# A change to a kernel

A Trainium2 kernel in raw Bass. Each change is traced through the code before it is run; then its result is given, and at the end why.

## The inputs

From the reference program:

~~~python
kernel_name = 'mk_gnn_ffn_d4_gnn_r8_af9ec4'
~~~

The reference program's inputs, by name, type and shape:

~~~text
x: float32 [384, 512]
src: int32 [6144]
dst: int32 [6144]
L0_gnn_Wv: float32 [512, 512]
L0_gnn_bv: float32 [512]
L0_gnn_Ww: float32 [1024, 1024]
L0_gnn_bw: float32 [1024]
L0_gnn_Wa: float32 [128, 1]
L0_gnn_ba: float32 [1]
L0_gnn_gamma: float32 [512]
L0_gnn_beta: float32 [512]
L1_gnn_W0: float32 [512, 512]
L1_gnn_b0: float32 [512]
L1_gnn_W1: float32 [512, 512]
L1_gnn_b1: float32 [512]
L1_gnn_W2: float32 [512, 512]
L1_gnn_b2: float32 [512]
L1_gnn_gn_weight: float32 [512]
L1_gnn_gn_bias: float32 [512]
L1_gnn_gn_mean_scale: float32 [512]
L1_ffn_w_up: float32 [256, 512]
L1_ffn_w_down: float32 [512, 256]
L2_gnn_W: float32 [512, 512]
L2_gnn_b: float32 [512]
L2_ffn_w_gating: float32 [512, 6]
L2_ffn_gamma: float32 [512]
L2_ffn_w1: float32 [6, 512, 256]
L2_ffn_w2: float32 [6, 256, 512]
L3_gnn_W_self: float32 [512, 512]
L3_gnn_W_neigh: float32 [512, 512]
L3_gnn_bias: float32 [512]
L3_gnn_gamma: float32 [512]
L3_gnn_beta: float32 [512]
L3_ffn_gate_w: float32 [64, 512]
L3_ffn_gate_b: float32 [64]
L3_ffn_w1: float32 [64, 512, 256]
L3_ffn_w3: float32 [64, 512, 256]
L3_ffn_w2: float32 [64, 256, 512]
~~~

## The kernel

This version passes the check below. Parts that the changes do not touch are left out, as marked.

~~~python
from contextlib import ExitStack
import concourse.bass as bass
from concourse import mybir
N = 384
D = 512
E = 6144
P = 128
NT = N // P
KD = D // P
ET = E // P
H = 8
HD = D // H
HW = 2 * HD
HV = HD + 1
F1 = 256
E2, F2 = 6, 256
E3, F3 = 64, 256
# ... lines 18 to 20 left out
EPS = 1e-5
NEG = -3.0e38
NEG_FLOOR = -1.0e37
# ... lines 24 to 34 stand in the diff
NOV = 8
OVER = 32
NTILE = E3 // 2 + NOV // 4
# ... lines 38 to 52 left out
AX = mybir.AxisListType.X
def build(nc, a, out):
    ctx = ExitStack()
    with ctx:
# ... lines 57 to 59 left out
        def S(name):
            if name not in sems:
                sems[name] = ctx.enter_context(nc.semaphore(name))
            return sems[name]
        tab_src = nc.dram_tensor("tab_src", (N, ROW), f32, kind="Internal").ap()
        tab_dst = nc.dram_tensor("tab_dst", (N, ROW), f32, kind="Internal").ap()
        score = nc.dram_tensor("score", (N * N, H), f32, kind="Internal").ap()
        tok_tab = nc.dram_tensor("tok_tab", (TOK, D), f32, kind="Internal").ap()
        slot_tab = nc.dram_tensor("slot_tab", (N * E3, 4), i32, kind="Internal").ap()
        pick_out = nc.dram_tensor("pick_out", (N * K3, D), f32, kind="Internal").ap()
        with nc.sbuf_tensor("R1", [P, 18432], f32) as R1:
# ... lines 71 to 73 left out
        with nc.sbuf_tensor("R2", [P, 18688], f32) as R2:
# ... lines 75 to 78 left out
        WK = R1[:, 15360:18432]
# ... lines 80 to 88 left out
        identb = sb("identb", P, bf16)
# ... lines 90 to 93 left out
        iota_h = sb("iota_h", N, f16)
# ... lines 95 to 107 left out
        xT = xT_s[:, :].rearrange("p (k n) -> p k n", k=KD)
        cnt = cnt_s[:, :].rearrange("p (t n) -> p t n", t=NT)
        cntI = cntI_s[:, :].rearrange("p (t n) -> p t n", t=NT)
        src_i, dst_i, row_i = (e_i[:, j * ET:(j + 1) * ET] for j in range(3))
        src_f, dst_f, key_f, dup_f = (e_f[:, j * ET:(j + 1) * ET] for j in range(4))
        src_h, dst_h = e_h[:, 0:ET], e_h[:, ET:2 * ET]
        w_e3 = w_e[:, :].rearrange("p (t h) -> p t h", h=H)
        rec4 = rec[:, :].rearrange("p (t k c) -> p t k c", t=NT, k=K3)
        def r1(o, n, **kw):
            return R1[:, o:o + n]
        Ww = r1(0, 8192).rearrange("p (c n) -> p c n", c=8)
        Wv = r1(8192, 2048).rearrange("p (k n) -> p k n", k=KD)
# ... lines 120 to 127 stand in the diff
        mtf = [r1(3072 * j, 3072) for j in range(NT)]
        half_max = R2[:, 1024:2560]
        pT = [xT_s[:, 512 * j:512 * j + 512] for j in range(3)] + [r1(10240 + 512 * j, 512) for j in range(15)]
        wbuf = [r1(3072 * j, 3072) for j in range(5)] + [R2[:, 7680 + 3072 * j:10752 + 3072 * j] for j in range(3)] + [own[:, 0:3072] for own in late]
        w13 = [w[:, 0:2048].rearrange("p (k n) -> p k n", k=KD) for w in wbuf]
        w2e = [w[:, 2048:3072].rearrange("p (c n) -> p c n", c=2) for w in wbuf]
        L1W = R2[:, 0:6144].rearrange("p (l k n) -> p l k n", l=3, k=KD)
        F2W2 = R2[:, 0:6144].rearrange("p (e c n) -> p e c n", e=E2, c=2)
        F2W1 = R2[:, 6144:12288].rearrange("p (e k n) -> p e k n", e=E2, k=KD)
        L2W = R2[:, 12288:14336].rearrange("p (k n) -> p k n", k=KD)
# ... lines 138 to 141 left out
        V = [R2[:, o:o + H * HV].rearrange("p (h c) -> p h c", c=HV) for o in (B0, B0 + H * HV, B0 + 5120)]
        wu = R2[:, B0 + 1536:B0 + 2560]
        wd = R2[:, B0 + 2560:B0 + 3584]
        bvr = R2[:, B0 + 3584:B0 + 4096]
        g0r = R2[:, B0 + 4096:B0 + 4608]
        b0r = R2[:, B0 + 4608:B0 + 5120]
        bwr = R2[:, B0 + 5120:B0 + 6144]
        oh = R2[:, 0:768].bitcast(bf16).rearrange("p (b s n) -> p b s n", b=2, s=2)
        war = R2[:, 768:896]
        bar = R2[:, 896:897]
# ... lines 152 to 162 left out
        hmid = [R2[:, 3584 + F3 * j:3584 + F3 * j + F3] for j in range(2)]
# ... lines 164 to 183 left out
        tok_w4 = tok_w[:, :].rearrange("p (t e c) -> p t e c", t=NT, e=E3)
# ... lines 185 to 204 left out
        pb = [ctx.enter_context(nc.psum_tensor(f"bank{j}", [P, 512], f32)) for j in range(8)]
        pbh = [b[:, :].bitcast(bf16) for b in pb]
# ... lines 207 to 215 left out
        def V_(name, n):
            if name not in small:
                small[name] = sm[:, used[0]:used[0] + n]
                used[0] += n
                assert used[0] <= 1536
            return small[name]
# ... lines 222 to 224 left out
        def rest(eng, one_expert, before=None, after=None):
# ... lines 226 to 237 left out
        def _(sp):
            sp.dma_start(x3, xin.rearrange(tiles, p=P)).then_inc(S("x_loaded"), 16)
            sp.dma_start(src_i, srcd.rearrange("(p t) -> p t", p=P)).then_inc(S("edges_loaded"), 16)
            sp.dma_start(dst_i, dstd.rearrange("(p t) -> p t", p=P)).then_inc(S("edges_loaded"), 16)
            ww = a["L0_Ww"].rearrange("(c p) n -> p c n", p=P)
            for row, name in ((war, "L0_Wa"), (bar, "L0_ba")):
# ... lines 244 to 246 left out
            sp.dma_start(bwr, a["L0_bw"].partition_broadcast(P)).then_inc(S("Ww_loaded_dst"), 16)
            for t in range(NT):
                sp.wait_ge(S("src_rows_ready"), 2 * t + 2)
# ... lines 250 to 256 stand in the diff
                sp.dma_start(row, a[name].partition_broadcast(P)).then_inc(S("Wv_loaded"), 16)
            sp.dma_start(wu.rearrange("p (k n) -> p k n", k=KD), a["L1_wu"].rearrange(chunks, p=P)).then_inc(S("bit_w_loaded"), 16)
            sp.dma_start(wd.rearrange("p (k n) -> p k n", k=2), a["L1_wd"].rearrange(chunks, p=P)).then_inc(S("bit_w_loaded"), 16)
            sp.wait_ge(S("consts_ready"), 1)
            spare = tok_tab[0:2 * P, :].rearrange("(p c) (j d) -> p c j d", c=2, d=P)[:, 1]
            sp.dma_start(spare, ident[:, None, :].to_broadcast([P, D // P, P])).then_inc(S("tokens_stored"), 16)
# ... lines 263 to 266 left out
            sp.wait_ge(S("V_ready"), NT)
            for j in range(2):
                sp.wait_ge(S(f"scores_stored{j}"), 8 * ET)
            own = score[0:N * P, :].rearrange("(p n) h -> p n h", p=P)
            sp.dma_start(mt[0][:, 0:N // 2], own[:, 0:N // 2]).then_inc(S("half_back"), 16)
            sp.dma_start(mt[0][:, N // 2:N], own[:, N // 2:N]).then_inc(S("read_back0"), 16)
            for i in range(1, NT):
                sp.dma_start(mt[i], score[N * P * i:N * P * (i + 1), :].rearrange("(p n) h -> p n h", p=P)).then_inc(S(f"read_back{i}"), 16)
            for j, name in enumerate(("L2_b", "L3_bias", "L3_gamma", "L3_beta")):
                sp.dma_start(rows[:, D * j:D * j + D], a[name].partition_broadcast(P)).then_inc(S("rows_loaded"), 16)
# ... lines 277 to 297 left out
            for t in range(NT):
                sp.wait_ge(S("xn_ready"), nth("8", t + 1))
                own = tok_tab[0:2 * P, :].rearrange("(p c) d -> p c d", c=2)[:, 0, :] if t == 0 else tok_tab[P + P * t:2 * P + P * t, :]
                sp.dma_start(own, xn3[:, t]).then_inc(S("tokens_stored"), 16)
# ... lines 302 to 311 left out
            for e in range(E3, E3 + NOV):
                over_e = sp.value_load(over_id[0:1, e - E3:e - E3 + 1], min_val=0, max_val=E3 - 1)
                sp.wait_ge(S("y_psum"), tile_of(e - NWB) + 1)
                sp.dma_start(wbuf[e % NWB], a["L3_w"][bass.ds(over_e, 1)].rearrange("e p n -> p (e n)")).then_inc(S(f"expert_w{e % NWB}"), 16)
            def load_rest(sp, s, e, nth_):
                sp.wait_ge(S("rest_turn"), nth_)
                sp.dma_start(rest_rec[:, :], slot_tab.rearrange("(s p e) c -> s p e c", s=NT, p=P)[s, :, bass.ds(e, 1), :]).then_inc(S("rest_loaded"), 16)
                sp.dma_start(wbuf[0], a["L3_w"][bass.ds(e, 1)].rearrange("e p n -> p (e n)")).then_inc(S("rest_loaded"), 16)
# ... lines 320 to 325 left out
        def _(pool):
            done = [0]
            def step(ins):
# ... lines 329 to 358 left out
            step(pool.memset(V_("zero", 1), 0.0))
            step(pool.memset(V_("minus_round", 1), -ROUND))
            step(pool.memset(V_("plus_round", 1), ROUND))
            step(pool.iota(rec4[:, 0, :, 0], pattern=[[0, K3]], base=0, channel_multiplier=2))
            step(pool.iota(rec4[:, 1:NT, :, 0], pattern=[[P, NT - 1], [0, K3]], base=2 * P, channel_multiplier=1))
            pool.iota(rec4[:, :, :, 1], pattern=[[P * K3, NT], [1, K3]], base=0, channel_multiplier=K3).then_inc(S("consts_ready"), 1)
            pool.memset(ga[NGF - 1], NEG).then_inc(S("no_token_ready"), 1)
            pool.wait_ge(S("no_token_ready"), 5)
            fill = score.rearrange("n h -> (n h)").rearrange("(q p c) -> q p c", p=P, c=1024)
            for q in range(9):
# ... lines 369 to 386 stand in the diff
                pool.wait_ge(S("w_ready"), t + 1)
                if t >= 2:
                    pool.wait_ge(S(f"scores_stored{t % 2}"), 16 * (t // 2))
                pool.indirect_dma_start(out=score[:, :], out_offset=bass.IndirectOffsetOnAxis(ap=row_i[:, t:t + 1], axis=0),
                                        in_=w_e3[:, t, :], in_offset=None, bounds_check=N * N - 1,
                                        oob_is_err=False).then_inc(S(f"scores_stored{t % 2}"), 16)
            for t in range(NEARLY):
                gather_src(t)
            pool.wait_ge(S("dst_rows_stored"), 16 * NT)
            for t in range(4):
# ... lines 397 to 411 stand in the diff
            pool.wait_ge(S("tokens_stored"), 16 * (NT + 1))
            def gather_tokens(i):
# ... lines 414 to 420 left out
                pool.indirect_dma_start(out=xg[j], out_offset=None, in_=tok_tab[:, :],
                                        in_offset=bass.IndirectOffsetOnAxis(ap=slot_tok[:, i:i + 1], axis=0),
# ... lines 423 to 439 left out
            def move_rest(pool, s, e, nth_):
                pool.wait_ge(S("rest_loaded"), nth_ * 32)
                hold(0)
                pool.indirect_dma_start(out=xg[0], out_offset=None, in_=tok_tab[:, :],
                                        in_offset=bass.IndirectOffsetOnAxis(ap=rest_rec[:, 0:1], axis=0),
                                        bounds_check=TOK - 1, oob_is_err=False).then_inc(S("rest_gathered"), 16)
                pool.wait_ge(S("rest_combined"), nth_)
# ... lines 447 to 449 left out
        def _(pe):
# ... lines 451 to 455 left out
            def project(t, bank, lhsT, rhs, cols_=slice(0, 512), chunks_=range(KD)):
                for k in chunks_:
                    last = pe.matmul(pb[bank][:, cols_], lhsT[:, k, P * t:P * t + P], rhs[:, k, :],
                                     start=(k == chunks_[0]), stop=(k == chunks_[-1]))
                return last
# ... lines 461 to 474 left out
            for t in range(NT):
# ... lines 476 to 478 left out
                for half in range(2):
                    if t:
                        pe.wait_ge(S("src_half_ready"), 2 * (t - 1) + half + 1)
                    project(t, 3 + half, xT, Ww[:, 0:4, D * half:D * half + D]).then_inc(S("src_rows_psum"), 1)
                    if t == 0:
                        if half == 0:
                            pe.wait_ge(S("edge_idx_ready"), 1)
                        keys(half)
            pe.wait_ge(S("Ww_loaded_dst"), 32)
            for t in range(NT):
                for half in range(2):
                    if t:
                        pe.wait_ge(S("dst_half_ready"), 2 * (t - 1) + half + 1)
# ... lines 492 to 511 stand in the diff
            for t in range(NT):
                for s in range(NT):
# ... lines 514 to 520 stand in the diff
                pe.wait_ge(S("shifted_ready"), NT * i + c + 1)
                for half in range(2):
                    u = 2 * (NT * i + c) + half
                    if u >= 2:
                        pe.wait_ge(S("probs_ready"), u - 1)
                    for j in range(4):
                        last = pe.transpose(pb[u % 2][:, P * j:P * j + P], mt[i][:, P * c:P * c + P, 4 * half + j], ident[:, :])
                    last.then_inc(S("scoresT_psum"), 1)
            def attend(i, c):
                pe.wait_ge(S("probs_ready"), 2 * (NT * i + c) + 2)
                if i == NT - 1 and c == 0:
                    pe.wait_ge(S("half_sc_ready"), 1)
# ... lines 533 to 547 left out
            for l in range(3):
                pe.wait_ge(S(f"L1W{l}_loaded"), 16)
                if l == 0:
                    for t in range(NT):
                        pe.wait_ge(S("xT_ready"), nth("3", t + 1))
                        project(t, 3 + t, xT, L1W[:, l]).then_inc(S("hw_psum"), 1)
# ... lines 554 to 606 left out
            for t in range(NT):
                pe.wait_ge(S("xT_ready"), nth("5", t + 1))
                project(t, 3 + t, xT, L2W).then_inc(S("graph5_psum"), 1)
# ... lines 610 to 703 left out
            def find_slots(i):
# ... lines 705 to 710 left out
                for e, part in parts(i):
                    for t in range(NT):
                        own = tok_w4[:, t, e, :] if e < E3 else over_tw4[:, t, e - E3, :]
# ... lines 714 to 751 left out
            def down(i):
# ... lines 753 to 755 left out
                else:
                    pe.wait_ge(S("place_used"), 1)
# ... lines 758 to 770 left out
            def combine(i):
                pe.wait_ge(S("spread_ready"), i + 1)
                pe.wait_ge(S("y_low_ready"), i + 1)
                for t in range(NT):
                    for c in range(2):
                        last = pe.matmul(pb[t][:, :], spread[i % NSM][:, P * t:P * t + P], y_part[i % 2][c], start=(i == 0 and c == 0), stop=False, skip_group_check=True)
# ... lines 777 to 779 left out
            find_part(1, 0, 1, F3).then_inc(S("slots_psum"), 1)
            pick_first_tokens()
            pe.wait_ge(S("slot_onehot"), 4 * NT)
            pe.wait_ge(S("early_codes"), 2)
# ... lines 784 to 790 stand in the diff
            find_part(2, 1, 4, F3 + 8).then_inc(S("slots_psum"), 1)
            transpose_tokens(1)
            find_slots(3)
# ... lines 794 to 809 left out
            def multiply_rest(pe, s, e, nth_):
                pe.wait_ge(S("rest_gathered"), nth_ * 16)
                for k in range(KD):
                    last = pe.transpose(pb[3][:, P * k:P * k + P], xg[0][:, P * k:P * k + P], ident[:, :])
                last.then_inc(S("rest_psum"), 1)
                pe.wait_ge(S("rest_evacuated"), nth_ * 4 - 3)
# ... lines 816 to 822 stand in the diff
                pe.wait_ge(S("rest_evacuated"), nth_ * 4 - 1)
                for c in range(2):
# ... lines 825 to 831 stand in the diff
            rest(pe, multiply_rest)
        @block.scalar
        def _(act_):
            def copy_T(norm, t):
                act_.wait_ge(S("xT_psum"), nth(norm, t + 1))
                act_.activation(xT[:, :, P * t:P * t + P], pb[t][:, :].rearrange("p (k n) -> p k n", k=KD), ACT.Copy).then_inc(S("xT_ready"), 1)
# ... lines 838 to 848 left out
            def row_root(t):
                roots((V_("rstd", 3)[:, t:t + 1], V_("mv", 6)[:, 2 * t + 1:2 * t + 2], LN_EPS))
# ... lines 851 to 855 left out
                copy_T("1", t)
            for t in range(NT):
# ... lines 858 to 864 stand in the diff
                    act_.activation(own, own, ACT.Copy, accum_out=w_e3[:, t, h:h + 1]).then_inc(S("heads_summed"), 1)
            for u in range(2 * NT * NT):
# ... lines 867 to 870 left out
                act_.activation(ye[:, t], ye[:, t], ACT.Exp).then_inc(S("yexp_ready"), 1)
            dv = V_("dis", 3), V_("dinv", 3), dinv_bc[:, :]
# ... lines 873 to 879 stand in the diff
            for t in range(NT):
                copy_T("3", t)
            for l in range(3):
                act_.wait_ge(S("hw_psum"), NT * l + 2)
                act_.activation(xws[:, 1, :], pb[4][:, :], ACT.Copy, scale=V_("dinv", 3)[:, 1:2]).then_inc(S("hw1_ready"), 1)
# ... lines 885 to 894 left out
            def take_convolved(t):
                act_.wait_ge(S("h_out_psum"), t + 1)
                act_.activation(x3[:, t, :], pb[3 + t][:, :], ACT.Copy).then_inc(S("x_ready"), 1)
# ... lines 898 to 911 left out
            for t in range(NT):
                act_.activation(xws[:, t, :], b2r, ACT.Copy, scale=V_("dis", 3)[:, t:t + 1]).then_inc(S("bias5_ready"), 1)
# ... lines 914 to 961 left out
            act_.activation(xeT[0], pb[3][:, :].rearrange("p (k n) -> p k n", k=KD), ACT.Copy).then_inc(S("xeT_ready"), 1)
            def copy_hT(i):
# ... lines 964 to 966 left out
                act_.activation(hT[i % 2], pb[6][:, 0:F3].rearrange("p (c n) -> p c n", c=2), ACT.Copy).then_inc(S("hT8_ready"), 1)
# ... lines 968 to 995 left out
        def _(dve):
            issued = [0]
            def go(ins):
                issued[0] += 1
                return ins.then_inc(S("dve_step"), 1)
# ... lines 1001 to 1005 left out
            def bc(ap, shape):
                return ap.to_broadcast(shape)
            ts, tt, stt = dve.tensor_scalar, dve.tensor_tensor, dve.scalar_tensor_tensor
            st = V_("st", 18).rearrange("p (t c) -> p t c", t=NT)
            mv = V_("mv", 6).rearrange("p (t c) -> p t c", t=NT)
            rstd = V_("rstd", 3)
# ... lines 1012 to 1024 left out
            def add_norm(scr):
                def add(t):
                    settle_but(0)
                    stt(x3[:, t, :], scr[:, t, :], rstd[:, t:t + 1], x3[:, t, :], ALU.mult, ALU.add).then_inc(S("x_ready"), 1)
                return add
            def layernorm(src, dst, norm=None, produce=None, produced=None, part=slice(0, D)):
# ... lines 1031 to 1041 left out
                for step in range(NT + 1):
                    t = step - 1
                    if step < NT:
                        dve.wait_ge(S("root_ready"), first_root + step + 1)
# ... lines 1046 to 1061 left out
            def tile_norm(dst, src, t):
                dve.wait_ge(S("root_ready"), asked[0])
                one(dve.reciprocal(rstd[:, t:t + 1], rstd[:, t:t + 1]))
                ts(dst[:, t, :], src[:, t, :], mv[:, t, 0:1], rstd[:, t:t + 1], ALU.subtract, ALU.mult).then_inc(S("xn_ready"), 1)
# ... lines 1066 to 1079 left out
            dve.engine_nop().then_inc(S("edge_idx_ready"), 1)
            dve.wait_ge(S("rows0_loaded"), 32)
            waL, waR = V_("waL", P), V_("waR", P)
# ... lines 1083 to 1085 left out
            heads = "p (h c) -> p h c"
            waL3 = bc(waL[:, None, :], [P, H // 2, P])
            def linear_part(row, half, ready, bias=None):
                own, o = lsc[:, D * half:D * half + D].rearrange(heads, h=H // 2), 2 * D + H // 2 * half
                share = row[:, o:o + H // 2]
                one(tt(own, row[:, D * half:D * half + D].rearrange(heads, h=H // 2), waL3, ALU.mult))
                if bias is None:
                    ins = dve.tensor_reduce(share, own, AX, ALU.add)
                else:
                    one(dve.tensor_reduce(share, own, AX, ALU.add))
                    ins = ts(share, share, bias, None, ALU.add)
                ins.then_inc(ready, 1)
            dup_scr, dup0_f = dup_s, V_("dup0_f", ET // 4)
            def seek_duplicates(g):
# ... lines 1100 to 1107 left out
                if g:
                    go(stt(dup_scr[:, P:2 * P], pb[7 - g % 2][:, 3 * P:4 * P], key_f[:, t:t + 1], ones,
                           ALU.is_equal, ALU.mult, accum_out=dup0_f[:, g:g + 1]))
# ... lines 1111 to 1113 left out
                stt(row_i[:, t:t + 4], dup_f[:, t:t + 4], 262144.0, key_f[:, t:t + 4], ALU.mult, ALU.add).then_inc(S("dup_used"), 1)
                dve.wait_ge(S("dup_used"), g + 1)
            for t in range(NT):
                for half in range(2):
                    dve.wait_ge(S("src_half_ready"), 2 * t + half + 1)
                    linear_part(ab[t], half, S("src_rows_ready"))
# ... lines 1120 to 1164 stand in the diff
            dve.wait_ge(S("onehot_used"), ET)
            for s in range(NT):
                go(dve.tensor_copy(cnt[:, s, :], pb[s][:, 0:N]))
# ... lines 1168 to 1170 left out
            go(dve.tensor_reduce(outdeg, cnt, AX, ALU.add))
# ... lines 1172 to 1174 left out
            settle()
            dve.engine_nop().then_inc(S("cnt_ready"), 1)
            for t in range(NT):
# ... lines 1178 to 1185 stand in the diff
                m = nmax[:, H * i:H * i + H]
                if i == 0:
                    dve.wait_ge(S("half_back"), 16)
# ... lines 1189 to 1198 left out
                for c in range(NT):
                    part = mt[i][:, P * c:P * c + P, :]
                    tt(part, part, bc(m[:, None, :], [P, P, H]), ALU.add).then_inc(S("shifted_ready"), 1)
# ... lines 1202 to 1211 left out
            ts(half_sc[:, 2:4], wsc, -0.5, None, ALU.mult).then_inc(S("half_sc_ready"), 1)
# ... lines 1213 to 1215 left out
            def take_attended(t):
                dve.wait_ge(S("attended_psum"), t + 1)
                own = [pb[2 + 2 * t + j][:, 0:4 * HV].rearrange("p (h c) -> p h c", c=HV) for j in range(2)]
# ... lines 1219 to 1250 left out
            go(stt(first, xn3[:, :, 64:112], 0.5, bc(fall48[:, None, :], [P, NT, 48]), ALU.is_gt, ALU.mult))
            go(ts(mark, xn3[:, :, 0], 0.5, None, ALU.is_gt))
            go(ts(flags[:, :, 1:3], xn3[:, :, 39:41], 0.5, None, ALU.is_gt))
            go(ts(V_("rstd_1", 3), rstd, 1.0, None, ALU.add))
# ... lines 1255 to 1261 stand in the diff
            idx_i = V_("idx_i", 9).bitcast(i32)
            go(ts(idx_i, far, -1.0, 16.0, ALU.mult, ALU.add))
            go(tt(shr, shr, both, ALU.subtract))
# ... lines 1265 to 1309 left out
            def shift(l, k):
                dve.wait_ge(S("relu_ready"), KD * l + k + 1)
                stt(nshift[:, k:k + 1], gsum[:, k:k + 1], -1.0 / N, bcol[5][:, k:k + 1], ALU.mult, ALU.mult).then_inc(S("shift_ready"), 1)
            def graph_norm(l, k):
# ... lines 1314 to 1318 left out
                ts(xT[:, k, :], gT[:, k, :], m, add, ALU.mult, ALU.add).then_inc(S("hT_ready"), 1)
            one(dve.reciprocal(dinv_bc[:, :], dinv_bc[:, :]))
            def quantise_weights(j, w):
# ... lines 1322 to 1325 left out
                dve.engine_nop().then_inc(S("wq_ready"), 1)
# ... lines 1327 to 1473 left out
            other, own = bc(g3[:, :, None, :], [P, NT, G3, G3]), bc(g3[:, :, :, None], [P, NT, G3, G3])
# ... lines 1475 to 1497 left out
            def onehots(i):
                if i >= NOH:
                    dve.wait_ge(S("slots_psum"), i - NOH + 1)
                for e, part in parts(i):
                    for t in range(NT):
                        if e < E3:
                            ts(slot_oh[i % NOH][:, t, part], iota_h[:, 1:CAP + 1], place1[:, t, e:e + 1], None, ALU.is_equal).then_inc(S("slot_onehot"), 1)
                        else:
                            ts(slot_oh[i % NOH][:, t, part], iota_h[:, CAP + 1:CAP + OVER + 1], over_place3[:, t, e - E3:e - E3 + 1], None, ALU.is_equal).then_inc(S("slot_onehot"), 1)
            def take_slots(i):
# ... lines 1508 to 1511 left out
                dve.tensor_reduce(slot_f[:, 2 * i + 1:2 * i + 2], v[:, 1:4], AX, ALU.add).then_inc(S("slot_ready"), 1)
# ... lines 1513 to 1517 left out
            def gate_hidden(i):
# ... lines 1519 to 1521 left out
                tt(hmid[i % 2], act[i % 2], pb[4 + i % 2][:, F3:2 * F3], ALU.mult).then_inc(S("hmid_ready"), 1)
            def spread_slots(i):
# ... lines 1524 to 1526 left out
                ts(spread[i % NSM], iota_m[:, :], slot_f[:, 2 * i:2 * i + 1], None, ALU.is_equal).then_inc(S("spread_ready"), 1)
            def split_result(i):
                dve.wait_ge(S("y_high_ready"), i + 1)
                stt(y_part[i % 2][1], pb[7][:, :], slot_f[:, 2 * i + 1:2 * i + 2], y_part[i % 2][0].bitcast(f32), ALU.mult, ALU.subtract).then_inc(S("y_low_ready"), 1)
# ... lines 1531 to 1566 left out
            def take_code(i):
                dve.wait_ge(S("slots_psum"), i)
                ts(slot_tok[:, i:i + 1], pb[6][:, F3:F3 + 1], float(TOK), None, ALU.add).then_inc(S("early_codes"), 1)
                dve.tensor_copy(slot_f[:, 2 * i:2 * i + 1], pb[6][:, F3:F3 + 1]).then_inc(S("early_codes"), 1)
            onehots(1)
            for e, part in parts(0):
                for t in range(NT):
                    ts(first_oh[:, t, part], iota_h[:, 1:CAP + 1], place1[:, t, e:e + 1], None, ALU.is_equal).then_inc(S("first_onehot"), 1)
            take_code(1)
            onehots(2)
            dve.tensor_copy(load_s[:, :], pb[7][:, E3 * NT:E3 * NT + E3]).then_inc(S("place_used"), 1)
            dve.wait_ge(S("place_used"), 1)
            one(tt(WK[:, 1088:1280], WK[:, 1088:1280], WK[:, 0:192], ALU.mult))
            wsum = V_("wsum", 3)
            one(dve.tensor_reduce(wsum, selw, AX, ALU.add))
# ... lines 1582 to 1585 left out
            take_code(2)
            part3 = "p (t e) -> p t e"
            w_left = WK[:, 1952:2144].rearrange(part3, t=NT)
# ... lines 1589 to 1595 stand in the diff
            go(dve.tensor_copy(idx8f, smi[:, 0:24]))
            dve.wait_ge(S("first_onehot"), 2 * NT)
            dve.tensor_copy(slot_oh[0], first_oh).then_inc(S("slot_onehot"), 2 * NT)
            onehots(3)
            dve.wait_ge(S("slots_psum"), 3)
            dve.tensor_copy(slot_f[:, 0:1], pb[6][:, F3:F3 + 1]).then_inc(S("slot_ready"), 1)
            dve.tensor_reduce(slot_f[:, 1:2], pb[6][:, F3 + 1:F3 + 4], AX, ALU.add).then_inc(S("slot_ready"), 2)
            dve.tensor_reduce(slot_f[:, 3:4], pb[6][:, F3 + 4:F3 + 7], AX, ALU.add).then_inc(S("slot_ready"), 3)
            dve.tensor_reduce(slot_f[:, 5:6], pb[6][:, F3 + 8:F3 + 11], AX, ALU.add).then_inc(S("slot_ready"), 3)
# ... lines 1605 to 1623 left out
            def find_picks():
# ... lines 1625 to 1636 left out
                for t in range(NT):
                    for k in range(K3):
                        c = K3 * t + k
                        go(stt(scr8[:, k, :], iota64[:, :], idx8f[:, c:c + 1], place[:, t, :], ALU.is_equal, ALU.mult, accum_out=pick_row_f[:, c:c + 1]))
                        go(stt(mine[:, k, :], iota64[:, :], idx8f[:, c:c + 1], selw[:, t, :], ALU.is_equal, ALU.mult, accum_out=recf[:, t, k, 2:3]))
# ... lines 1642 to 1644 left out
            def gate_rest(dve, s, e, nth_):
                dve.wait_ge(S("rest_loaded"), nth_ * 32)
                dve.tensor_copy(rest_tok, rest_rec[:, 0:1]).then_inc(S("rest_named"), 1)
                dve.wait_ge(S("rest_named"), 2 * nth_ - 1)
                ts(rest_code, rest_tok, -float(TOK), None, ALU.add).then_inc(S("rest_named"), 1)
# ... lines 1650 to 1656 stand in the diff
                tt(x3[:, t, :], x3[:, t, :], pb[t][:, :], ALU.add).then_inc(S("x_ready"), 1)
def kernel(x, src, dst, **w):
    import numpy as np
# ... lines 1660 to 1684 left out
    ins = {k: nc.dram_tensor(k, v.shape, mybir.dt.from_np(v.dtype), kind="ExternalInput").ap() for k, v in arrays.items()}
# ... lines 1686 to 1689 left out
~~~

## The check

Each version is built for the chip and then run in the instruction-level simulator with its race detector on. The run must end, and the outputs must be finite and agree with the reference within bounds. A version can fail by a data race, a semaphore race, a deadlock, NaN or inf, wrong values, a read of memory that it has not written, or a refusal by the build. The simulator fills memory that was never written with NaN and refuses most reads of bytes that still belong to an earlier tile.

## Change 1, to the kernel above

~~~diff
--- before.py
+++ after.py
@@ -24,11 +24,14 @@
 ROUND = 1.5 * 2.0 ** 23
 SLOPE = 0.01
 ROW = 2 * D + H
-NGF = 18
-NEARLY = 16
+NGF = 15
+NEARLY = 13
+BY_PE = tuple(range(7, ET, 8))
+BY_DMA = tuple(t for t in range(ET) if t not in BY_PE)
+NDMA = len(BY_DMA)
+LEAD = 6
 DUP_TABLE, DUP_EARLY = 2, 5
 NGD = 6
-V_FROM = 4
 NWB = 11
 TOK = 512
 CAP = 64
@@ -120,8 +123,10 @@
         dup_s = R2[:, 1024:1536].bitcast(bf16)
         prod = [R2[:, 1536:2560], r1(ROW * NGD, 1024)]
         lsc = prod[0]
-        ab = [R2[:, 2560 + ROW * j:2560 + ROW * j + ROW] for j in range(NT)]
-        ga = [r1(10240 + ROW * j, ROW) for j in range(7)] + [R2[:, 12288 + ROW * j:12288 + ROW * j + ROW] for j in range(6)]
+        ab = [R2[:, 2560 + ROW * j:2560 + ROW * j + ROW] for j in range(NT)] + [R2[:, 15384 + ROW * j:15384 + ROW * j + ROW] for j in range(NT)]
+        oh_pe = R2[:, 5656:6040].bitcast(bf16).rearrange("p (s n) -> p s n", s=2)
+        nodes_oh = r1(17464, 768).rearrange("p (s t e) -> p s t e", s=2, t=NT)
+        ga = [r1(10240 + ROW * j, ROW) for j in range(7)] + [R2[:, 12288 + ROW * j:12288 + ROW * j + ROW] for j in range(3)]
         ga += [late[0][:, ROW * j:ROW * j + ROW] for j in range(3)] + [late[1][:, ROW * j:ROW * j + ROW] for j in range(2)]
         gd = [r1(ROW * j, ROW) for j in range(NGD)]
         mt = [r1(3072 * j, 3072).rearrange("p (n h) -> p n h", h=H) for j in range(NT)]
@@ -250,7 +255,7 @@
                 sp.dma_start(tab_src[P * t:P * t + P, :], ab[t]).then_inc(S("src_rows_stored"), 16)
             for t in range(NT):
                 sp.wait_ge(S("dst_rows_ready"), 2 * t + 2)
-                sp.dma_start(tab_dst[P * t:P * t + P, :], ab[t]).then_inc(S("dst_rows_stored"), 16)
+                sp.dma_start(tab_dst[P * t:P * t + P, :], ab[NT + t]).then_inc(S("dst_rows_stored"), 16)
             sp.wait_ge(S("rows_added"), 3)
             sp.dma_start(Wv, a["L0_Wv"].rearrange(chunks, p=P)).then_inc(S("Wv_loaded"), 16)
             for row, name in ((bvr, "L0_bv"), (g0r, "L0_gamma"), (b0r, "L0_beta")):
@@ -369,18 +374,18 @@
                 pool.dma_start(fill[q], ga[NGF - 1][:, 0:1024]).then_inc(S("score_filled"), 16)
             pool.wait_ge(S("edge_idx_ready"), 1)
             pool.wait_ge(S("src_rows_stored"), 16 * NT)
-            def gather_src(t):
-                j = t % NGF
-                if t == NGF - 1:
+            def gather_src(u):
+                j, t = u % NGF, BY_DMA[u]
+                if u == NGF - 1:
                     pool.wait_ge(S("score_filled"), 16 * 9)
-                if t >= NGF:
-                    pool.wait_ge(S("rows_added"), t - NGD + 1)
+                if u >= NGF:
+                    pool.wait_ge(S("rows_added"), BY_DMA[u - NGD] + 1)
                 pool.indirect_dma_start(out=ga[j], out_offset=None, in_=tab_src[:, :],
-                                        in_offset=bass.IndirectOffsetOnAxis(ap=src_i[:, t:t + 1], axis=0)).then_inc(S("first_src_rows") if t < NEARLY else S("next_src_rows") if t < NGF else S(f"edge_rows{t % NGD}"), 16)
-            def gather_dst(t):
-                j = t % NGD
-                if t >= NGD:
-                    pool.wait_ge(S("rows_added"), t - NGD + 1)
+                                        in_offset=bass.IndirectOffsetOnAxis(ap=src_i[:, t:t + 1], axis=0)).then_inc(S("first_src_rows") if u < NEARLY else S("next_src_rows") if u < NGF else S(f"edge_rows{u % NGD}"), 16)
+            def gather_dst(u):
+                j, t = u % NGD, BY_DMA[u]
+                if u >= NGD:
+                    pool.wait_ge(S("rows_added"), BY_DMA[u - NGD] + 1)
                 pool.indirect_dma_start(out=gd[j], out_offset=None, in_=tab_dst[:, :],
                                         in_offset=bass.IndirectOffsetOnAxis(ap=dst_i[:, t:t + 1], axis=0)).then_inc(S(f"edge_rows{j}"), 16)
             def scatter_score(t):
@@ -397,15 +402,18 @@
                 gather_dst(t)
             for t in range(NEARLY, NGF):
                 gather_src(t)
-            for t in range(ET):
-                if t + 4 < ET:
-                    gather_dst(t + 4)
-                if NGF <= t + 4 < ET:
-                    gather_src(t + 4)
-                if t >= 2:
-                    scatter_score(t - 2)
-            scatter_score(ET - 2)
-            scatter_score(ET - 1)
+            scattered = 0
+            for u in range(NDMA):
+                if u + 4 < NDMA:
+                    gather_dst(u + 4)
+                if NGF <= u + 4 < NDMA:
+                    gather_src(u + 4)
+                while scattered <= BY_DMA[u] - 2:
+                    scatter_score(scattered)
+                    scattered += 1
+            while scattered < ET:
+                scatter_score(scattered)
+                scattered += 1
             pool.wait_ge(S("x_ready"), NT * 6)
             for j in range(1, NXG):
                 step(pool.memset(xg[j], 0.0))
@@ -492,20 +500,58 @@
                     project(t, (5, 0)[half], xT, Ww[:, 4:8, D * half:D * half + D]).then_inc(S("dst_rows_psum"), 1)
             for g in range(DUP_TABLE, DUP_EARLY):
                 keys(g)
+            pe.wait_ge(S("src_rows_ready"), 2 * NT)
+            pe.wait_ge(S("dst_rows_ready"), 2 * NT)
+            def turn_onehots(t):
+                i = BY_PE.index(t)
+                pe.wait_ge(S("pe_onehot_ready"), i + 1)
+                if i:
+                    pe.wait_ge(S("w_ready"), BY_PE[i - 1] + 1)
+                for b in range(2):
+                    for s in range(NT):
+                        last = pe.transpose(pbh[5][:, P * (NT * b + s):P * (NT * b + s) + P], oh_pe[:, b, P * s:P * s + P], identb[:, :])
+                last.then_inc(S("pe_onehot_turned"), 1)
+            def take_rows(t, share):
+                i = BY_PE.index(t)
+                if share == 0:
+                    pe.wait_ge(S("nodes_onehot"), i + 1)
+                    if i:
+                        pe.wait_ge(S("prod_ready"), BY_PE[i - 1] + 1)
+                    if 1 <= i <= NT:
+                        pe.wait_ge(S("V_ready"), i)
+                b, s = share // NT, share % NT
+                own = nodes_oh[:, b, s, :]
+                for half in range(2):
+                    last = pe.matmul(pb[3 + half][:, :], own, ab[share][:, D * half:D * half + D], start=(share == 0), stop=(share == 2 * NT - 1))
+                last = pe.matmul(pb[5][:, 400:400 + H], own, ab[share][:, 2 * D:ROW], start=(share == 0), stop=(share == 2 * NT - 1), skip_group_check=True)
+                if share == 2 * NT - 1:
+                    last.then_inc(S("edge_rows_psum"), 1)
+            def project_v(v):
+                pe.wait_ge(S("Wv_loaded"), 64)
+                pe.wait_ge(S("prod_ready"), BY_PE[v] + 1)
+                project(v, 4, xT, Wv).then_inc(S("V_psum"), 1)
             pe.wait_ge(S("src_half_ready"), 2 * NT)
             pe.wait_ge(S("dst_half_ready"), 2 * NT)
             for e in range(ET):
                 if e % 4 == 0 and e // 4 >= DUP_EARLY:
                     keys(e // 4)
-                if e % 4 == 2 and V_FROM <= e // 4 < V_FROM + NT:
-                    v = e // 4 - V_FROM
-                    if v == 0:
-                        pe.wait_ge(S("Wv_loaded"), 64)
-                    project(v, 3 + v, xT, Wv).then_inc(S("V_psum"), 1)
-                pe.wait_ge(S("onehot_ready"), e + 1)
+                ahead = [t for t in BY_PE if 0 <= t - e <= LEAD]
+                if ahead:
+                    step = LEAD - (ahead[0] - e)
+                    if step == 0:
+                        turn_onehots(ahead[0])
+                    elif step <= 2 * NT and ahead[0] != e:
+                        take_rows(ahead[0], step - 1)
+                        if step == LEAD - 1:
+                            take_rows(ahead[0], step)
+                elif e // 8 in range(1, 1 + NT):
+                    project_v(e // 8 - 1)
+                own = oh_pe if e in BY_PE else oh[:, e % 2]
+                if e not in BY_PE:
+                    pe.wait_ge(S("onehot_ready"), e + 1)
                 for s in range(NT):
-                    last = pe.matmul(pb[s][:, 0:N], oh[:, e % 2, 0, P * s:P * s + P], oh[:, e % 2, 1, :],
-                                     start=(e == 0), stop=(e == ET - 1))
+                    last = pe.matmul(pb[s][:, 0:N], own[:, 0, P * s:P * s + P], own[:, 1, :],
+                                     start=(e == 0), stop=(e == ET - 1), skip_group_check=True)
                 last.then_inc(S("onehot_used"), 1)
             pe.wait_ge(S("cnt_ready"), 1)
             pe.wait_ge(S("dup_used"), 12)
@@ -514,7 +560,7 @@
                     pe.matmul(pb[6][:, t:t + 1], cnt[:, s, P * t:P * t + P], ones[:, 0:1], start=(s == 0), stop=(s == NT - 1))
             for s in range(NT):
                 pe.matmul(pb[7][:, 0:N], ones[:, :], cnt[:, s, :], start=(s == 0), stop=(s == NT - 1))
-            pe.wait_ge(S("bit_abs_ready"), 2)
+            pe.wait_ge(S("cnt_ready"), 3)
             pe.matmul(pb[6][:, 8:10], ones[:, :], V_("wabs", 2), start=True, stop=True).then_inc(S("deg_neigh_psum"), 1)
             pe.wait_ge(S("V_ready"), NT)
             def transpose_scores(i, c):
@@ -784,7 +830,7 @@
             find_part(2, 0, 1, F3).then_inc(S("slots_psum"), 1)
             up(0)
             pe.wait_ge(S("early_codes"), 4)
-            pe.wait_ge(S("weights_split"), 1)
+            pe.wait_ge(S("place_used"), 2)
             pe.wait_ge(S("slot_onehot"), 6 * NT)
             find_part(0, 0, 4, F3)
             find_part(1, 1, 4, F3 + 4)
@@ -816,7 +862,7 @@
                 for k in range(KD):
                     last = pe.matmul(pb[4][:, :], xeT[0][:, k, :], w13[0][:, k, :], start=(k == 0), stop=(k == KD - 1))
                 last.then_inc(S("rest_psum"), 1)
-                pe.wait_ge(S("rest_hmid"), nth_)
+                pe.wait_ge(S("rest_spread"), nth_ * 2)
                 for c in range(2):
                     last = pe.transpose(pb[6][:, P * c:P * c + P], hmid[0][:, P * c:P * c + P], ident[:, :])
                 last.then_inc(S("rest_psum"), 1)
@@ -825,7 +871,6 @@
                     last = pe.matmul(pb[7][:, :], hT[0][:, c, :], w2e[0][:, c, :], start=(c == 0), stop=(c == 1))
                 last.then_inc(S("rest_psum"), 1)
                 pe.wait_ge(S("rest_evacuated"), nth_ * 4)
-                pe.wait_ge(S("rest_spread"), nth_)
                 for t in range(NT):
                     last = pe.matmul(pb[t][:, :], rest_oh[:, P * t:P * t + P], rest_y, start=False, stop=True, skip_group_check=True)
                 last.then_inc(S("rest_combined"), 1)
@@ -858,7 +903,12 @@
                 for half in range(2):
                     act_.wait_ge(S("src_rows_psum"), 2 * t + half + 1)
                     act_.activation(ab[t][:, D * half:D * half + D], pb[3 + half][:, :], ACT.Copy).then_inc(S("src_half_ready"), 1)
+            def turn_back(i):
+                act_.wait_ge(S("pe_onehot_turned"), i + 1)
+                act_.activation(r1(17464, 768), pbh[5][:, 0:2 * N], ACT.Copy).then_inc(S("nodes_onehot"), 1)
             for t in range(ET):
+                if t + LEAD in BY_PE:
+                    turn_back(BY_PE.index(t + LEAD))
                 act_.wait_ge(S("prod_ready"), t + 1)
                 for h in range(H):
                     own = prod[t % 2][:, P * h:P * h + P]
@@ -873,7 +923,7 @@
             roots(*((v, v, 1.0) for v in dv))
             row_roots()
             row_roots()
-            act_.wait_ge(S("shifter_in_ready"), 1)
+            act_.wait_ge(S("half_sc_ready"), 2)
             for t in range(NT):
                 act_.activation(x3[:, t, :], x3[:, t, :], ACT.Identity, scale=V_("rstd_1", 3)[:, t:t + 1], bias=V_("nmr", 3)[:, t:t + 1]).then_inc(S("shifter_added"), 1)
             row_roots()
@@ -1120,45 +1170,63 @@
                     if t == 0:
                         seek_duplicates(half)
             for t in range(NT):
-                dve.wait_ge(S("src_rows_stored"), 16 * NT)
                 dve.wait_ge(S("Ww_loaded_dst"), 32)
                 for half in range(2):
                     dve.wait_ge(S("dst_rows_psum"), 2 * t + half + 1)
-                    tt(ab[t][:, D * half:D * half + D], pb[(5, 0)[half]][:, :], bwr[:, D * half:D * half + D], ALU.add).then_inc(S("dst_half_ready"), 1)
+                    tt(ab[NT + t][:, D * half:D * half + D], pb[(5, 0)[half]][:, :], bwr[:, D * half:D * half + D], ALU.add).then_inc(S("dst_half_ready"), 1)
                     dve.wait_ge(S("dst_half_ready"), 2 * t + half + 1)
-                    linear_part(ab[t], half, S("dst_rows_ready"), bar)
+                    linear_part(ab[NT + t], half, S("dst_rows_ready"), bar)
             wabs = V_("wabs", 2)
             for g in range(DUP_TABLE, DUP_EARLY):
                 seek_duplicates(g)
             def add_linear(t):
                 dve.wait_ge(S("heads_summed"), H * (t + 1))
-                tt(w_e3[:, t, :], w_e3[:, t, :], ga[t % NGF][:, 2 * D:ROW], ALU.add).then_inc(S("w_ready"), 1)
+                share = pb[5][:, 400:400 + H] if t in BY_PE else ga[BY_DMA.index(t) % NGF][:, 2 * D:ROW]
+                tt(w_e3[:, t, :], w_e3[:, t, :], share, ALU.add).then_inc(S("w_ready"), 1)
+            def onehots_for(o, t, ready):
+                go(ts(o[:, 0, :], iota_h[:, :], src_f[:, t:t + 1], None, ALU.is_equal))
+                ts(o[:, 1, :], iota_h[:, :], dst_f[:, t:t + 1], None, ALU.is_equal).then_inc(ready, 1)
             for t in range(ET):
                 if t >= 2:
                     dve.wait_ge(S("onehot_used"), t - 1)
-                go(ts(oh[:, t % 2, 0, :], iota_h[:, :], src_f[:, t:t + 1], None, ALU.is_equal))
-                ts(oh[:, t % 2, 1, :], iota_h[:, :], dst_f[:, t:t + 1], None, ALU.is_equal).then_inc(S("onehot_ready"), 1)
+                if t in BY_PE:
+                    dve.engine_nop().then_inc(S("onehot_ready"), 1)
+                else:
+                    onehots_for(oh[:, t % 2], t, S("onehot_ready"))
+                if t + LEAD in BY_PE:
+                    i = BY_PE.index(t + LEAD)
+                    if i:
+                        dve.wait_ge(S("onehot_used"), BY_PE[i - 1] + 1)
+                    onehots_for(oh_pe, t + LEAD, S("pe_onehot_ready"))
                 settle()
                 if t % 4 == 0 and t // 4 >= DUP_EARLY:
                     seek_duplicates(t // 4)
-                if t % 4 == 3 and V_FROM <= t // 4 < V_FROM + NT:
-                    v = t // 4 - V_FROM
+                if t % 8 == 1 and 1 <= t // 8 < 1 + NT:
+                    v = t // 8 - 1
                     dve.wait_ge(S("Wv_loaded"), 64)
                     dve.wait_ge(S("V_psum"), v + 1)
                     go(dve.tensor_copy(V[v][:, :, HD], ones[:, 0:H]))
-                    tt(V[v][:, :, 0:HD], pb[3 + v][:, :].rearrange(heads, h=H), bvr.rearrange(heads, h=H), ALU.add).then_inc(S("V_ready"), 1)
-                j = t % NGF
-                if t == 0:
-                    dve.wait_ge(S("first_src_rows"), 16 * NEARLY)
-                if t == NEARLY:
-                    dve.wait_ge(S("next_src_rows"), 16 * (NGF - NEARLY))
-                dve.wait_ge(S(f"edge_rows{t % NGD}"), 16 * sum(1 if e < NGF else 2 for e in range(t % NGD, t + 1, NGD)))
-                tt(ga[j], ga[j], gd[t % NGD], ALU.add).then_inc(S("rows_added"), 1)
-                dve.wait_ge(S("rows_added"), t + 1)
+                    tt(V[v][:, :, 0:HD], pb[4][:, :].rearrange(heads, h=H), bvr.rearrange(heads, h=H), ALU.add).then_inc(S("V_ready"), 1)
                 if t >= 2:
                     dve.wait_ge(S("heads_summed"), H * (t - 1))
-                stt(prod[t % 2].rearrange(heads, h=H), ga[j][:, 0:2 * D].rearrange(heads, h=H), 0.0, bc(waR[:, None, :], [P, H, P]),
-                    ALU.max, ALU.mult).then_inc(S("prod_ready"), 1)
+                waR3 = bc(waR[:, None, :], [P, H, P])
+                if t in BY_PE:
+                    dve.wait_ge(S("edge_rows_psum"), BY_PE.index(t) + 1)
+                    for half, ready in enumerate(("rows_added", "prod_ready")):
+                        stt(prod[t % 2][:, D * half:D * half + D].rearrange(heads, h=H // 2), pb[3 + half][:, :].rearrange(heads, h=H // 2), 0.0,
+                            waR3[:, 0:H // 2], ALU.max, ALU.mult).then_inc(S(ready), 1)
+                else:
+                    u = BY_DMA.index(t)
+                    j = u % NGF
+                    if u == 0:
+                        dve.wait_ge(S("first_src_rows"), 16 * NEARLY)
+                    if u == NEARLY:
+                        dve.wait_ge(S("next_src_rows"), 16 * (NGF - NEARLY))
+                    dve.wait_ge(S(f"edge_rows{u % NGD}"), 16 * sum(1 if e < NGF else 2 for e in range(u % NGD, u + 1, NGD)))
+                    tt(ga[j], ga[j], gd[u % NGD], ALU.add).then_inc(S("rows_added"), 1)
+                    dve.wait_ge(S("rows_added"), t + 1)
+                    stt(prod[t % 2].rearrange(heads, h=H), ga[j][:, 0:2 * D].rearrange(heads, h=H), 0.0, waR3,
+                        ALU.max, ALU.mult).then_inc(S("prod_ready"), 1)
                 if t:
                     add_linear(t - 1)
             add_linear(ET - 1)
@@ -1178,8 +1246,8 @@
                 go(ts(xn3[:, t, :], xn3[:, t, :], 1.0, None, ALU.subtract))
                 go(tt(x3[:, t, :], x3[:, t, :], b0r, ALU.add))
             dve.wait_ge(S("bit_w_loaded"), 32)
-            dve.tensor_reduce(wabs[:, 0:1], wu, AX, ALU.add, apply_absolute_value=True).then_inc(S("bit_abs_ready"), 1)
-            dve.tensor_reduce(wabs[:, 1:2], wd, AX, ALU.add, apply_absolute_value=True).then_inc(S("bit_abs_ready"), 1)
+            dve.tensor_reduce(wabs[:, 0:1], wu, AX, ALU.add, apply_absolute_value=True).then_inc(S("cnt_ready"), 1)
+            dve.tensor_reduce(wabs[:, 1:2], wd, AX, ALU.add, apply_absolute_value=True).then_inc(S("cnt_ready"), 1)
             nmax = V_("nmax", 24)
             dis, dinv, wsc, half_sc = V_("dis", 3), V_("dinv", 3), V_("wsc", 2), V_("half_sc", 4)
             def row_max(i):
@@ -1255,7 +1323,7 @@
             settle()
             far = V_("far", 9)
             go(dve.tensor_reduce(far, V_("first", 144).rearrange("p (c i) -> p c i", i=16), AX, ALU.max))
-            stt(V_("nmr", 3), mv[:, :, 0], -1.0, rstd, ALU.mult, ALU.mult).then_inc(S("shifter_in_ready"), 1)
+            stt(V_("nmr", 3), mv[:, :, 0], -1.0, rstd, ALU.mult, ALU.mult).then_inc(S("half_sc_ready"), 1)
             go(tt(both, shl, shr, ALU.mult))
             settle()
             idx = V_("idx", 9)
@@ -1589,7 +1657,7 @@
             one(dve.tensor_copy(tok_w4[:, :, :, 1], selw[:, :, :]))
             one(tt(w_left, selw[:, :, :], tok_w4[:, :, :, 1], ALU.subtract))
             one(dve.tensor_copy(tok_w4[:, :, :, 2], w_left))
-            tt(tok_w4[:, :, :, 3], w_left, tok_w4[:, :, :, 2], ALU.subtract).then_inc(S("weights_split"), 1)
+            tt(tok_w4[:, :, :, 3], w_left, tok_w4[:, :, :, 2], ALU.subtract).then_inc(S("place_used"), 1)
             for t in range(NT):
                 go(dve.max_index(smi[:, 8 * t:8 * t + 8], top8[:, 8 * t:8 * t + 8], masked[:, t, :]))
             settle()
@@ -1650,7 +1718,7 @@
                 dve.wait_ge(S("rest_named"), 2 * nth_)
                 ts(rest_oh, iota_m[:, :], rest_code, rest_rec[:, 2:3].bitcast(f32), ALU.is_equal, ALU.mult).then_inc(S("rest_spread"), 1)
                 dve.wait_ge(S("rest_evacuated"), nth_ * 4 - 2)
-                tt(hmid[0], act[0], pb[4][:, F3:2 * F3], ALU.mult).then_inc(S("rest_hmid"), 1)
+                tt(hmid[0], act[0], pb[4][:, F3:2 * F3], ALU.mult).then_inc(S("rest_spread"), 1)
             rest(dve, gate_rest, find_picks, lambda: dve.wait_ge(S("rest_combined"), E3 * NT))
             for t in range(NT):
                 dve.wait_ge(S("combined"), NTILE + t)
~~~

### Trace

1. Hunks in order.
 - Constants: NGF 18→15, NEARLY 16→13; BY_PE = 7, 15, 23, 31, 39, 47; BY_DMA has 42 entries; LEAD 6; V_FROM is gone.
 - Buffers: `ab` gains three rows in R2 from 15384; `oh_pe` is R2 5656:6040; `nodes_oh` is R1 17464:18232; `ga` loses three R2 slots.
 - SP stores `ab[NT + t]`. The Pool gathers are reindexed by u.
 - PE gains `turn_onehots`, `take_rows` and a moved `project_v`. It touches banks 3, 4, 5 and the semaphores pe_onehot_ready, pe_onehot_turned, nodes_onehot and edge_rows_psum.
 - Semaphore merges: bit_abs_ready→cnt_ready, weights_split→place_used, rest_hmid→rest_spread, shifter_in_ready→half_sc_ready.
 - ACT gains `turn_back`; DVE gains the BY_PE branch.

2. Space. ROW = 1032. `ab[0..2]` covers 2560:5656, and `oh_pe` is 384 f32 = 768 bf16, shaped (2, 384), at 5656:6040. R2 `ga` is now 12288:15384, and the new `ab` covers 15384:18480, under 18688. R1 `ga` covers 10240:17464, and `nodes_oh` ends at 18232, under 18432. `prod[1]` is R1 6192:7216 and Wv is 8192:10240. The `ga` count is 7+3+3+2 = 15 = NGF. B0 is in unprinted lines. In the old layout V, bvr and bwr lay between `ab` and `ga`: B0+6144 ≤ 12288 and B0 ≥ 5656. If B0 were 5656, `oh_pe` would lie on V[0]. B0 = 6144 fits 12288 exactly; the line is left out, so it is not guessed.

3. WK = R1 15360:18432 overlaps `nodes_oh`, but WK also overlapped `ga[5]` and `ga[6]` before, so it belongs to a later phase. Is ACT's write type right? `r1(17464, 768)` is f32, read from `pbh[5][:, 0:2 * N]`, 768 bf16. The matmul then uses f32 `own` with f32 `ab`: K = 128 nodes, M = 128 edges, N = 512. The types match.

4. Transpose. `oh_pe[:, b, P*s:...]` is [edge, node]; turned, it is [node, edge]. Six blocks of 128 bf16 fill columns 0:768 bf16, which is f32 columns 0:384. The linear part sits at 400:408, so the bank holds both. A transpose clears the bank's written bits, by the PSUM page of the Trainium skill, yet it is issued before the group's first matmul, which starts anew. Within one t the transposes (step 0) precede `take_rows`. The output pairs are aligned, and bf16 out of a bf16 input is the allowed case.

5. Bank 5 reuse. `turn_onehots` for i ≥ 1 waits `w_ready` ≥ BY_PE[i-1]+1, after `add_linear` has read 400:408. For i = 0, bank 5 was read by the dst tiles; `dst_rows_ready` 6 closes it. Can ACT's read of bank 5 collide with PE's write to it? `take_rows` share 0 waits `nodes_onehot`, so the read ends first.

6. PE schedule for t = 7. At e = 1, step = 6-6 = 0: turn. e = 2: step 1, share 0. e = 3: share 1. e = 4: share 2. e = 5: step 4, share 3. e = 6: step 5, share 4, and since step == LEAD-1, share 5. e = 7: step 6 ≤ 6 but ahead[0] == e, nothing. All six shares run, and `edge_rows_psum` rises at e = 6. e = 8: ahead empty, since 15-8 = 7 > 6; 8//8 = 1, so `project_v(0)`. e = 9 turns 15.

7. DVE for the same trips. At t = 1 it makes `oh_pe` for 7 after its ordinary onehots. PE at e = 1 waits `pe_onehot_ready` 1 before it uses onehot 1; at t = 1 DVE has no wait before that. At t = 2 DVE waits `onehot_used` 1, fine. At t = 3 it waits `onehot_used` 2, which needs PE past e = 1, met. ACT at t = 1 runs `turn_back(0)` before its heads and waits `pe_onehot_turned`. PE e = 2 waits `nodes_onehot` 1, from ACT at t = 1 before `prod_ready` 2. ACT must first finish t = 0, needing only `prod_ready` 1 from DVE t = 0. No cycle.

8. t = 7 on DVE: waits `onehot_used` 6 (PE past e = 5), increments `onehot_ready` by a nop, skips the LEAD branch (13 is not in BY_PE), then waits `edge_rows_psum` 1. PE at e = 6 needs `onehot_ready` 7 only after the shares; fine. The nop's increment is in count order with a DVE compute increment: could it complete before the onehot of t = 6? The count could then reach 7 early, from a different increment. DVE at t = 6 runs `settle()` after the onehots and waits for `prod` work before t = 7; the t = 7 `onehot_used` wait also covers e ≤ 5. `settle()` waits on dve_step, and the second `ts` increments `ready`, not dve_step. Later in t = 6, `rows_added` ≥ 7 is waited on, from a later instruction on DVE's FIFO. The order closes there, as completion of a later engine instruction.

9. `oh_pe` reuse: at t = 9 DVE waits `onehot_used` ≥ 8, that is e = 7 done. PE e = 8 comes before and needs `project_v(0)`: `Wv_loaded` and `prod_ready` 8, set by DVE t = 7. Then e = 8 needs `onehot_ready` 9, from DVE t = 8. DVE t = 9 starts with `onehot_used` 8, then `onehots_for`, then `pe_onehot_ready` 2, then waits `V_psum` 1. `project_v(0)` is at e = 8, earlier, met. `turn_onehots(15)` at e = 9 waits `w_ready` 8: `add_linear(7)` runs at the end of DVE t = 8. ACT `turn_back(1)` at its t = 9 waits `pe_onehot_turned` 2, which needs `w_ready` 8, from `heads_summed` 64 at ACT t = 7. No cycle.

10. `take_rows(15, 0)` at e = 10 waits `prod_ready` 8 and `V_ready` 1, from DVE t = 9. DVE t = 10 waits `onehot_used` 9, e = 8. Fine. Last: t = 47 turns at e = 41; i = 5, so no V wait. V tiles end at t = 25, e = 24. Bank 4 project for v = 1 at e = 16 waits `prod_ready` 16.

11. `Wv_loaded` follows SP's `rows_added` ≥ 3, reached at DVE t = 2. Wv at R1 8192:10240 touches no `gd` (0:6192). bvr and g0r lie between B0+3584 and B0+5120, and bwr was read earlier.

12. `rows_added` in the BY_PE branch: the half 0 increment is on `rows_added`, so counts stay t+1. Pool's `gather_dst(u)` waits BY_DMA[u-6]+1. u = 13: BY_DMA[7] = 8, waits 9. `gather_src(15)` into `ga[0]` also waits BY_DMA[9]+1 = 11 while `ga[0]` was last read by `add_linear(0)` at t = 1, and by `stt` before. `rows_added` 11 comes in DVE t = 10, after those reads issued; DVE is FIFO, and t = 2's `heads_summed` wait is beyond the `prod` stage. Slot u-15 is 0, far behind. Closed.

13. `edge_rows` count: sum over e in range(u%6, u+1, 6), 1 below NGF and 2 from it. u = 15: e = 3, 9, 15 gives 1+1+2 = 4. `gather_dst(3)`, (9), (15), `gather_src(15)` all use edge_rows3. In flight together? `gather_dst(21)` waits `rows_added` after u = 15. Clean. First src: 13×16; next: u = 13, 14, sum 32. `u == NGF-1` waits `score_filled` before overwriting `ga[14]`, the fill source.

14. Pool order: prologue src 0..12, dst 0..3, src 13, 14, then u: dst u+4, src u+4 when ≥ 15. `scatter_score` runs up to BY_DMA[u]-2. u = 7: BY_DMA = 8, scatters 5, 6 in one trip (u = 6 reached 4). `scatter(6)` waits `w_ready` 7 from DVE t = 7, which needs no gather beyond u = 6. Afterwards u = 8 issues `dst(12)`. Does DVE t = 8 need u = 7, issued at trip 3? Yes, done. Scatter reuse waits on 16*(t//2) stay right.

15. dst phase: `ab[NT+t]` overlaps nothing in early use, and the removed `src_rows_stored` wait goes with the new rows. PE reads `ab` after `src_rows_ready` 6 and `dst_rows_ready` 6. Do these cover the half columns too? `src_half_ready` 6 and `dst_half_ready` 6 follow before the loop. The linear columns `2D:ROW` have one increment per half, each on its `tensor_reduce` (source rows) or its `ts` (dst rows). Is `ab[0..2]` overwritten during the loop? `prod[0]` is 1536:2560, dup_s 1024:1536, `oh` 0:768. hmid and L1W come later.

16. L1W is R2 0:6144, L2W 12288:14336; F2W1 reaches 12288. SP loads them in unprinted lines, later than the readback waits; earlier `oh` and `prod` at R2 0 needed the same end. `scores_stored` 8*ET implies all `w_ready`, hence all `take_rows`. But mt loads at R1 0:9216 and weights into `late` follow the same gate as printed.

17. Does start with bank sharing clash? In bank 5, share 0's start marks columns 400:408 in all four quadrants, and turned data at 0:384 was already copied. In bank 3 and 4, each is its own group. bank 3 and 4 at t = 7 were earlier read by ACT in `src_half_ready`, awaited as 6. Keys use banks 6 and 7. cnt uses banks 0 to 2 with 384 columns; bank 0 was used by dst half 1, awaited through `dst_half_ready`.

18. DVE reads bank 3 in `stt` for half 0 while PE might write bank 3 next: share 0 waits `prod_ready` of that t, set by half 1, later on FIFO. DVE reads bank 5 in `add_linear(7)` at t = 8 while PE writes bank 4 only; `w_ready` guards. The `stt` has one PSUM tensor input and waR3 in SBUF, legal.

19. V tile: DVE reads bank 4 at t = 9, then `V_ready` 1; PE's next bank 4 write waits `V_ready` i. `take_rows(31)` waits `V_ready` 3. `project_v` for v = 0 writes bank 4 after `prod_ready` 8.

20. Merged semaphores. cnt_ready: nop gives 1, reductions give 3. PE waits 1 then 3; the increments are on DVE in order. place_used: a copy gives 1 and the split gives 2; PE's `down` waits 1, and DVE waits 1. rest_spread: 2 per rest, spread first; wait 2*nth covers both, and the spread wait before combining is implied. The next rest's first increment follows `rest_loaded`, which comes after the turn. half_sc_ready: `half_sc` 1 by DVE, then nmr 2; PE waits 1 for `half_sc`, and nmr is emitted far later in DVE order. Each wait has DVE FIFO order behind it.

21. Precision. One-hot f32 matmuls of gathered rows reproduce the values nearly exactly; a fp32 matmul sums 0 and one value per share. `BY_PE` in class bodies of comprehension sits at module level, so it resolves.

22. Weighing. Nothing certain has been met. Riskiest is bank 5, where the turned one-hots and the linear shares meet, closed by `pe.wait_ge(S("w_ready"), BY_PE[i - 1] + 1)` and `nodes_onehot`. The remaining doubt is the left-out B0 against `oh_pe` and the nop that increments `onehot_ready`. The forecast is a pass.

Verdict before the run: it passes the check (chance of passing: 69 in 100).

### Result

The version passed the check. It also gave the right result on a Trainium2 chip.

## Why change 1 passed

A near version failed with a data race:

~~~text
PsumBankConflict: PSUM bank conflict (core 0): DVE READ(bank0) and the earlier PE WRITE(bank0) both use PSUM bank 0, partitions 0-31, and nothing orders them: the earlier instruction is PE instruction #153 and engine DVE is only synchronized with PE instructions through #145.
Prior Instruction I-1577 :  PE Matmult wait:S[onehot_ready]>=9 out=[dt.float32@bank0_set:[[512, 128], [1, 384]]] in=[dt.bfloat16@R2_set+384:[[37376, 128], [1, 384]], dt.bfloat16@R2_set:[[37376, 128], [1, 128]]] start_tensor_calc=False stop_tensor_calc=False tile_size=(128, 128) tile_position=(0, 0) 
[cut]
~~~

From that version to this one (the hunks that bear on the fault; 2 others are left out):

~~~diff
--- before.py
+++ after.py
@@ -506,4 +506,6 @@
                 i = BY_PE.index(t)
                 pe.wait_ge(S("pe_onehot_ready"), i + 1)
+                if i:
+                    pe.wait_ge(S("w_ready"), BY_PE[i - 1] + 1)
                 for b in range(2):
                     for s in range(NT):
@@ -515,15 +517,18 @@
                     pe.wait_ge(S("nodes_onehot"), i + 1)
                     if i:
-                        pe.wait_ge(S("w_ready"), BY_PE[i - 1] + 1)
+                        pe.wait_ge(S("prod_ready"), BY_PE[i - 1] + 1)
+                    if 1 <= i <= NT:
+                        pe.wait_ge(S("V_ready"), i)
                 b, s = share // NT, share % NT
                 own = nodes_oh[:, b, s, :]
                 for half in range(2):
                     last = pe.matmul(pb[3 + half][:, :], own, ab[share][:, D * half:D * half + D], start=(share == 0), stop=(share == 2 * NT - 1))
-                last = pe.matmul(pb[0][:, 400:400 + H], own, ab[share][:, 2 * D:ROW], start=(share == 0), stop=(share == 2 * NT - 1), skip_group_check=True)
+                last = pe.matmul(pb[5][:, 400:400 + H], own, ab[share][:, 2 * D:ROW], start=(share == 0), stop=(share == 2 * NT - 1), skip_group_check=True)
                 if share == 2 * NT - 1:
                     last.then_inc(S("edge_rows_psum"), 1)
             def project_v(v):
                 pe.wait_ge(S("Wv_loaded"), 64)
-                project(v, 5, xT, Wv).then_inc(S("V_psum"), 1)
+                pe.wait_ge(S("prod_ready"), BY_PE[v] + 1)
+                project(v, 4, xT, Wv).then_inc(S("V_psum"), 1)
             pe.wait_ge(S("src_half_ready"), 2 * NT)
             pe.wait_ge(S("dst_half_ready"), 2 * NT)
@@ -1180,5 +1182,5 @@
             def add_linear(t):
                 dve.wait_ge(S("heads_summed"), H * (t + 1))
-                share = pb[0][:, 400:400 + H] if t in BY_PE else ga[BY_DMA.index(t) % NGF][:, 2 * D:ROW]
+                share = pb[5][:, 400:400 + H] if t in BY_PE else ga[BY_DMA.index(t) % NGF][:, 2 * D:ROW]
                 tt(w_e3[:, t, :], w_e3[:, t, :], share, ALU.add).then_inc(S("w_ready"), 1)
             def onehots_for(o, t, ready):
~~~

The place most likely to break is DVE's PSUM read in `add_linear`: for an edge tile in `BY_PE` it takes the linear share from PSUM while PE goes on with the count matmuls in `pb[s][:, 0:N]`, banks 0 to 2. The near version kept the share in `pb[0][:, 400:400 + H]`, disjoint columns of the same bank.

The message names PE instruction #153, waiting `onehot_ready` >=9 and writing 384 columns of bank 0: the `e = 8` count matmul. The unordered DVE read is likely `add_linear(7)`, issued at DVE `t = 8`; the message does not print it. DVE had waited only for `onehot_used` 7, and nothing made PE hold `e = 8`.

The deciding rule is in the message and on the PSUM page: a bank collides by bank and quadrant, whatever the columns. In the passing version the share is in `pb[5][:, 400:400 + H]`, a bank that count matmuls never write. Bank 5's next writer is `turn_onehots`, which waits `pe.wait_ge(S("w_ready"), BY_PE[i - 1] + 1)`, an increment of that very read; `project_v` writes bank 4 instead.

By the same page, the near version's `start=(share == 0)` in bank 0 also clears the written bits under the running counts.

The trace in hindsight. The forecast was right. Step 5 decided it: `w_ready` orders bank 5's read before the next transposes, and step 17 places the counts in banks 0 to 2.

Step 18 is false where it says "while PE writes bank 4 only": during `add_linear(7)` at DVE `t = 8`, PE at `e = 8` also writes `pb[0]`, `pb[1]` and `pb[2]`. That is the near version's collision; bank 5 still escapes it.

Step 2 left `B0` open, since its line is not printed, and step 16 leaned on unprinted loads. The pass settles both for this build, and also the doubt about the `engine_nop` increment of `onehot_ready`.

To carry over. When a change adds a small matmul result that another engine reads from PSUM during a running accumulation, check every writer of that whole bank, not only the columns, and find the wait that holds the next writer until the read is done.
